# A change to a kernel

A Trainium2 kernel in Tile for eight cores. Each change is traced through the code before it is run; then its result is given, and at the end why.

## The inputs

From the reference program:

~~~python
kernel_name = 'mk_decoder_postln_d1_seqx_r4_8b5b1a'
~~~

The reference program's inputs, by name, type and shape, before any split over the cores:

~~~text
x: bfloat16 [16, 256, 256]
ctx_768: bfloat16 [16, 256, 192]
L0_attn_mu_k: bfloat16 [256]
L0_attn_mu_v: bfloat16 [256]
L0_attn_mu_r: bfloat16 [256]
L0_attn_Wk: bfloat16 [256, 256]
L0_attn_Wv: bfloat16 [256, 256]
L0_attn_Wr: bfloat16 [256, 256]
L0_attn_W_out: bfloat16 [256, 256]
L0_attn_w: bfloat16 [256]
L0_attn_u: bfloat16 [256]
L0_xattn_Wq: bfloat16 [256, 256]
L0_xattn_bq: bfloat16 [256]
L0_xattn_Wk: bfloat16 [192, 256]
L0_xattn_bk: bfloat16 [256]
L0_xattn_Wv: bfloat16 [192, 256]
L0_xattn_bv: bfloat16 [256]
L0_xattn_Wo: bfloat16 [256, 256]
L0_xattn_bo: bfloat16 [256]
L0_ffn_w_gate: bfloat16 [16, 256]
L0_ffn_w1_e: bfloat16 [16, 128, 256]
L0_ffn_w3_e: bfloat16 [16, 128, 256]
L0_ffn_w2_e: bfloat16 [16, 256, 128]
L0_ffn_w1_s: bfloat16 [256, 256]
L0_ffn_w3_s: bfloat16 [256, 256]
L0_ffn_w2_s: bfloat16 [256, 256]
~~~

## The kernel

This version passes the check below. Parts that the changes do not touch are left out, as marked.

~~~python
from contextlib import ExitStack
import concourse.bass as bass
import concourse.tile as tile
from concourse import mybir
from concourse.libnrt import PhysicalAddress, logical_to_physical_core_id
from concourse.masks import make_identity
BF = mybir.dt.bfloat16
F32 = mybir.dt.float32
ALU = mybir.AluOpType
ACTF = mybir.ActivationFunctionType
AX = mybir.AxisListType
CORES = ("core_a", "core_b", "hbm")
POOL, PE, ACT, DVE = (mybir.EngineType.Pool, mybir.EngineType.PE, mybir.EngineType.Activation, mybir.EngineType.DVE)
# ... lines 14 to 21 left out
def kernel(tc, ins, outs):
# ... lines 23 to 25 left out
    I = {k.replace("L0_", ""): v[tuple(slice(None) for _ in v.shape)] for k, v in ins.items()}
    with ExitStack() as es:
        con = es.enter_context(tc.sbuf_pool(name="con", bufs=1))
        wk = es.enter_context(tc.sbuf_pool(name="wk", bufs=2))
# ... lines 30 to 34 left out
        kM = con.tile([128, 2, 8, 512], BF, name="kM")
        vaug = con.tile([128, 4, 16, 17], BF, name="vaug")
        low = con.tile([128, 4, 4], F32, name="low")
        upp = con.tile([128, 4, 4], F32, name="upp")
        with tc.manual_schedule(engines={POOL}):
            for m, n in enumerate(("attn_mu_k", "attn_mu_v", "attn_mu_r", "attn_w", "attn_u")):
# ... lines 41 to 43 left out
                nc.gpsimd.dma_start(out=vec[m:m + 1, :], in_=I[n].unsqueeze(0))
            nc.gpsimd.memset(vaug[:, :, :, 16:17], 1.0)
            nc.gpsimd.memset(low[:], 0.0)
            nc.gpsimd.memset(upp[:], 0.0)
            for i in range(4):
                if i > 0:
                    nc.gpsimd.memset(low[:, i, 0:i], 1.0)
                if i < 3:
                    nc.gpsimd.memset(upp[:, i, i + 1:4], 1.0)
            nc.gpsimd.memset(kM[:].rearrange("p c h k -> p (c h k)").bitcast(F32), 0.0)
        wz = con.tile([128, 512], BF, name="wz")
        nc.vector.memset(wz[:], 0.0)
# ... lines 56 to 58 left out
        for m, n in enumerate(("attn_Wk", "attn_Wv", "attn_Wr", "attn_W_out")):
            (nc.scalar, nc.sync)[m % 2].dma_start(out=wa[:, m], in_=I[n].rearrange("(o p) d -> p o d", p=128))
        for m, n in enumerate(("xattn_bq", "xattn_bk", "xattn_bv")):
            nc.sync.dma_start(out=vec[5 + m:6 + m, :], in_=I[n].unsqueeze(0))
# ... lines 63 to 77 left out
            nc.sync.dma_start(out=we2[:, e], in_=I["ffn_w2_e"][e].rearrange("(o p) f -> p o f", p=128))
        for t, n in ((wqx, "xattn_Wq"), (wox, "xattn_Wo")):
            nc.sync.dma_start(out=t[:], in_=I[n].rearrange("(c p) d -> p c d", p=128))
        wg = con.tile([16, 256], BF, name="wg")
        nc.sync.dma_start(out=wg[:], in_=I["ffn_w_gate"][:, :])
        bo = con.tile([1, 256], BF, name="bo")
        nc.sync.dma_start(out=bo[:], in_=I["xattn_bo"].unsqueeze(0))
        wsh = con.tile([128, 3, 2, 256], BF, name="wsh")
        for m, n in enumerate(("ffn_w1_s", "ffn_w3_s", "ffn_w2_s")):
            nc.sync.dma_start(out=wsh[:, m], in_=I[n].rearrange("(o p) d -> p o d", p=128))
        mine = con.tile([128, 1536], BF, name="mine")
        wall = con.tile([128, 8, 1536], BF, name="wall")
        xs = con.tile([128, 2, 8, 2, 2, 16], BF, name="xs")
        xr = con.tile([128, 2, 8, 2, 2, 16], BF, name="xr")
        ysend = con.tile([128, 4, 256], BF, name="ysend")
        gat = con.tile([128, 4, 8, 256], BF, name="gat")
        xT = con.tile([128, 2, 32, 16], BF, name="xT")
        EK = con.tile([128, 2, 2, 2, 16, 17], BF, name="EK")
        nc.vector.memset(EK[:].rearrange("p h c k b t -> p (h c k b) t")[:, :, 0:1], 0.0)
        m01 = con.tile([128, 32, 17], BF, name="m01")
        nc.vector.memset(m01[:], 1.0)
        nc.vector.memset(m01[:, :, 0:1], 0.0)
        mhalf = con.tile([128, 1], F32, name="mhalf")
        nc.vector.memset(mhalf[:], -0.5)
        eb = con.tile([128, 16], F32, name="eb")
        nc.vector.memset(eb[:], 2.718281828459045)
        epsb = con.tile([128, 1], F32, name="epsb")
        nc.vector.memset(epsb[:], 1e-5)
        ones = con.tile([1, 128], BF, name="ones")
        nc.vector.memset(ones[:], 1.0)
        cc = es.enter_context(tc.collective(
            replica_groups=G, shared_outs=[wall[:], xr[:], gat[:]], sems=7))
        vT = con.tile([128, 2, 16], F32, name="vT")
        omu = con.tile([128, 2, 3], F32, name="omu")
        dec = con.tile([128, 2, 3], F32, name="dec")
        wT = con.tile([128, 3, 2, 256], BF, name="wT")
        w1 = con.tile([128, 3, 2, 256], BF, name="w1")
        w2 = con.tile([128, 3, 2, 256], BF, name="w2")
        wo = con.tile([128, 2, 256], BF, name="wo")
        amask = con.tile([128, 2, 544], F32, name="amask")
        S = con.tile([128, 2, 2, 544], F32, name="S")
        O = con.tile([128, 2, 2, 2, 256], BF, name="O")
        E = con.tile([128, 2, 512], F32, name="E")
        sgr = con.tile([128, 2, 512], BF, name="sgr")
        D = con.tile([128, 2, 512], F32, name="D")
        rd = con.tile([128, 2, 512], BF, name="rd")
        ns = con.tile([128, 2, 512], BF, name="ns")
        y = con.tile([128, 2, 2, 256], BF, name="y")
        ctxT = con.tile([128, 2, 512], BF, name="ctxT")
        wsT = con.tile([128, 3, 2, 256], BF, name="wsT")
        wgT = con.tile([128, 2, 16], BF, name="wgT")
        bvb = con.tile([128, 2], BF, name="bvb")
        bor = con.tile([1, 256], BF, name="bor")
        bqs = con.tile([128, 2], F32, name="bqs")
        kb = con.tile([128, 2, 512], BF, name="kb")
        def stat(p):
            mv = wk.tile([128, 2], F32, name="mv", tag="mv", bufs=6)
            st = wk.tile([128, 6], F32, name="st", tag="st", bufs=4)
            nc.vector.bn_stats(out=st[:], in_=p)
            nc.vector.bn_aggr(out=mv[:], in_=st[:])
            return mv
        def rstd(mv):
            rs = wk.tile([128, 1], F32, name="rs", tag="rs", bufs=6)
            nc.vector.tensor_scalar(out=rs[:], in0=mv[:, 1:2], scalar1=1e-5, scalar2=None, op0=ALU.add)
            nc.gpsimd.tensor_tensor(out=rs[:], in0=rs[:], in1=mhalf[:], op=ALU.pow)
            return rs
        def normalise(dst, p, mv, rs):
            nc.vector.tensor_scalar(out=dst, in0=p, scalar1=mv[:, 0:1], scalar2=rs[:], op0=ALU.subtract, op1=ALU.mult)
        es.enter_context(tc.manual_schedule(engines={PE}))
        with tc.psum_pool(name="psA", bufs=1) as ps, tc.manual_schedule(engines={ACT, DVE, POOL}):
            def trt(dt=BF):
                return ps.tile([128, 512 if dt == F32 else 1024], dt, name="tr", tag="tr", bufs=2)
            def mmt():
                return ps.tile([128, 512], F32, name="mm", tag="mm", bufs=6)
            p = mmt()
            for _ in range(10):
                nc.tensor.matmul(p[:], lhsT=wz[:, 0:128], rhs=wz[:], start=True, stop=True)
            for c in range(2):
                t = trt()
                for i in range(4):
# ... lines 158 to 174 stand in the diff
            for m in range(3):
                for d in range(2):
                    nc.vector.tensor_scalar(out=w1[:, m, d], in0=wT[:, m, d], scalar1=vT[:, d, m:m + 1], scalar2=None, op0=ALU.mult)
                    nc.vector.tensor_scalar(out=w2[:, m, d], in0=wT[:, m, d], scalar1=omu[:, d, m:m + 1], scalar2=None, op0=ALU.mult)
            for c in range(2):
                nc.vector.tensor_scalar(out=amask[:, c], in0=m01[:].rearrange("p b t -> p (b t)"), scalar1=dec[:, c, 1:2], scalar2=None, op0=ALU.mult)
            pkvr = [[], []]
            def proj(h):
                for m in range(3):
                    p = mmt()
                    pkvr[h].append(p)
                    for c in range(2):
                        pc = p[:, c * 256:(c + 1) * 256].rearrange("p (b t) -> p b t", t=16)
                        for d, w in ((0, w1), (0, w2), (1, w2), (1, w1)):
# ... lines 189 to 199 stand in the diff
                nc.vector.tensor_tensor(out=EK[:, h, c, 1, :, 1:17], in0=pkvr[h][1][:, c * 256:(c + 1) * 256].rearrange("p (b t) -> p b t", t=16),
                                        in1=EK[:, h, c, 0, :, 1:17], op=ALU.mult)
            def scan(h, c):
                nc.vector.tensor_tensor_scan(out=S[:, h, c], data0=amask[:, c], data1=EK[:, h, c].rearrange("p k b t -> p (k b t)"),
                                             initial=0.0, op0=ALU.mult, op1=ALU.add)
            def outs_(h, c):
# ... lines 206 to 217 stand in the diff
            def wout(h):
                for i in range(2):
                    p = mmt()
                    po[h].append(p)
                    q = p[:, 0:256]
                    for c in range(2):
                        nc.tensor.matmul(q, lhsT=y[:, h, c, i * 128:(i + 1) * 128], rhs=wo[:, c], start=c == 0, stop=False)
                    for c in range(2):
                        nc.tensor.matmul(q[:, c * 128:(c + 1) * 128], lhsT=xT[:, c, h * 16 + i * 8:h * 16 + i * 8 + 8].rearrange("p b t -> p (b t)"), rhs=ident[:], start=False, stop=c == 1)
            def ln1_stat(h):
                mv = wk.tile([128, 2, 2], F32, name="mv2", tag="mv2", bufs=2)
                rs = wk.tile([128, 2], F32, name="rs2", tag="rs2", bufs=2)
                sts = [wk.tile([128, 6], F32, name="st2", tag="st2", bufs=4) for _ in range(2)]
                for i in range(2):
                    nc.vector.bn_stats(out=sts[i][:], in_=po[h][i][:, 0:256])
                for i in range(2):
                    nc.vector.bn_aggr(out=mv[:, i], in_=sts[i][:])
                nc.scalar.activation(out=rs[:], in_=mv[:, :, 1], func=ACTF.Ln, bias=epsb[:])
                nc.scalar.activation(out=rs[:], in_=rs[:], func=ACTF.Exp, scale=-0.5)
                ln1[h] = (mv, rs)
            def ln1_norm(h):
                mv, rs = ln1[h]
                nb = wk.tile([128, 1], F32, name="nb", tag="nb", bufs=2)
                nc.vector.scalar_tensor_tensor(out=nb[:], in0=mv[:, 1, 0:1], scalar=-1.0, in1=rs[:, 1:2], op0=ALU.mult, op1=ALU.mult)
                nc.scalar.activation(out=x1[:, h, 1], in_=po[h][1][:, 0:256], func=ACTF.Identity, scale=rs[:, 1:2], bias=nb[:])
                nc.vector.tensor_scalar(out=x1[:, h, 0], in0=po[h][0][:, 0:256], scalar1=mv[:, 0, 0:1], scalar2=rs[:, 0:1], op0=ALU.subtract, op1=ALU.mult)
            def x1_send(h):
                ts = [trt(), trt()]
                for i in range(2):
                    for c in range(2):
                        nc.tensor.transpose(ts[i][:, c * 128:(c + 1) * 128], x1[:, h, i, c * 128:(c + 1) * 128], ident[:])
                for i in range(2):
                    eng = nc.scalar.copy if i else nc.vector.tensor_copy
                    eng(out=xs[:, h].rearrange("p s t c b -> p c (s t) b")[:, :, :, i * 8:(i + 1) * 8],
                        in_=ts[i][:, 0:256].rearrange("p (c b t) -> p c t b", c=2, t=16))
                cc.remote_dma_broadcast_einops(
                    xr[:, h].rearrange("p r t c b -> p r (t c b)"), xs[:, h].rearrange("p s t c b -> p s (t c b)"),
                    remote_sem=cc.sems[1 + h], rearrange="R p S f -> S p R f")
            def w_out_T():
                t = trt()
                for d in range(2):
                    for o in range(2):
                        nc.tensor.transpose(t[:, d * 256 + o * 128:d * 256 + (o + 1) * 128], wa[:, 3, o, d * 128:(d + 1) * 128], ident[:])
                nc.scalar.copy(out=wo[:].rearrange("p c d -> p (c d)"), in_=t[:, 0:512])
            def ctx_T():
                for n, w in ((0, 128), (1, 64)):
                    t = trt()
                    for k in range(4):
                        nc.tensor.transpose(t[0:w, k * 128:(k + 1) * 128], ctx[:, k, n * 128:n * 128 + w], ident[:])
                    nc.scalar.copy(out=ctxT[0:w, n], in_=t[0:w, 0:512])
            def k_proj():
                for c in range(2):
                    p = trt(F32)
                    nc.tensor.matmul(p[:], lhsT=wkx[:, 0, c * 128:(c + 1) * 128], rhs=ctxT[:, 0], start=True, stop=False)
# ... lines 272 to 278 stand in the diff
                    k = k2 * 2 + j
                    nc.tensor.matmul(p[:, j * 256:(j + 1) * 256], lhsT=ctxT[:, 0, k * 128:(k + 1) * 128], rhs=wvx[:, 0], start=True, stop=False)
                    nc.tensor.matmul(p[:, j * 256:(j + 1) * 256], lhsT=ctxT[0:64, 1, k * 128:(k + 1) * 128], rhs=wvx[0:64, 1], start=False, stop=True)
                nc.scalar.copy(out=vaug[:, k2 * 2:k2 * 2 + 2, :, 0:16].rearrange("p k h d -> p (k h) d"), in_=p[:].rearrange("p (h d) -> p h d", d=16))
            def experts_T(e):
                t = trt()
                for k in range(2):
                    nc.tensor.transpose(t[:, k * 128:(k + 1) * 128], we1[:, e, k * 128:(k + 1) * 128], ident[:])
                    nc.tensor.transpose(t[:, 256 + k * 128:256 + (k + 1) * 128], we3[:, e, k * 128:(k + 1) * 128], ident[:])
                    nc.tensor.transpose(t[:, 512 + k * 128:512 + (k + 1) * 128], we2[:, e, k], ident[:])
                nc.scalar.copy(out=mine[:, e * 768:(e + 1) * 768], in_=t[:, 0:768])
            def bias_row():
                nc.vector.tensor_copy(out=bvb[:], in_=vT[:, :, 7])
                nc.vector.tensor_scalar(out=bqs[:], in0=vT[:, :, 5], scalar1=0.25, scalar2=None, op0=ALU.mult)
                p = trt(F32)
                for c in range(2):
                    nc.tensor.matmul(p[0:1, 0:256], lhsT=bvb[:, c:c + 1], rhs=wox[:, c], start=c == 0, stop=c == 1)
                nc.vector.tensor_tensor(out=bor[:], in0=p[0:1, 0:256], in1=bo[:], op=ALU.add)
            def shared_T():
                for m in range(3):
                    t = trt()
                    for k in range(2):
                        for o in range(2):
                            nc.tensor.transpose(t[:, k * 256 + o * 128:k * 256 + (o + 1) * 128], wsh[:, m, o, k * 128:(k + 1) * 128], ident[:])
                    nc.scalar.copy(out=wsT[:, m].rearrange("p k f -> p (k f)"), in_=t[:, 0:512])
                t = trt()
                for c in range(2):
# ... lines 306 to 345 stand in the diff
        cc.wait_inc(cc.sems[1], 16, acquire=[xr[:, 0]])
        cc.wait_inc(cc.sems[2], 16, acquire=[xr[:, 1]])
        qT = con.tile([128, 2, 2, 256], BF, name="qT")
        on = con.tile([128, 4, 256], BF, name="on")
        oT = con.tile([128, 4, 2, 128], BF, name="oT")
        x2 = con.tile([128, 4, 256], BF, name="x2")
        x2T = con.tile([128, 4, 2, 128], BF, name="x2T")
        xcp = con.tile([128, 2, 2, 256], BF, name="xcp")
        rec = con.tile([128, 4, 16], F32, name="rec")
        wB = con.tile([128, 4, 16, 128], BF, name="wB")
        ez = con.tile([128, 4, 16], F32, name="ez")
        comb = con.tile([128, 4, 16], BF, name="comb")
        o_ = out.rearrange("(r t) (h p) d -> t h p r d", t=2, p=128)
        with tc.psum_pool(name="psX", bufs=1, reuse_waits="tile") as ps:
            def bank2():
                return ps.tile([128, 2, 512], F32, name="b2", tag="b2", bufs=2)
            def bank1():
                return ps.tile([128, 512], F32, name="b1", tag="b1", bufs=2)
            def misc(dt=F32):
                return ps.tile([128, 512 if dt == F32 else 1024], dt, name="misc", tag="misc", bufs=2)
            for b in range(2):
                pq = bank2()
                for c in range(2):
                    for k in range(2):
                        nc.tensor.matmul(pq[:, c, 0:256].rearrange("p (r h q) -> p r h q", r=8, h=2), lhsT=wqx[:, k, c * 128:(c + 1) * 128],
                                         rhs=xr[:, :, :, b, k, :].rearrange("p h r q -> p r h q"), start=k == 0, stop=k == 1)
                nc.vector.tensor_scalar(out=qT[:, 0, b], in0=pq[:, 0, 0:256], scalar1=0.25, scalar2=bqs[:, 0:1], op0=ALU.mult, op1=ALU.add)
                nc.scalar.activation(out=qT[:, 1, b], in_=pq[:, 1, 0:256], func=ACTF.Identity, scale=0.25, bias=bqs[:, 1:2])
            for b in range(2):
                for c in range(2):
                    nc.gpsimd.tensor_copy(out=xcp[:, b, c, :].rearrange("p (r h q) -> p r h q", r=8, h=2),
                                          in_=xr[:, :, :, b, c, :].rearrange("p h r q -> p r h q"))
            opt, ptt, accs = {}, {}, {}
            def scores(n):
                u, c, g = n // 4, n % 4 // 2, n % 2
                b, qt = u // 2, u % 2
                sc = bank2()
                for i in range(4):
                    for kt in range(2):
                        nc.tensor.matmul(sc[:, i // 2, (i % 2) * 256 + kt * 128:(i % 2) * 256 + (kt + 1) * 128],
                                         lhsT=kM[:, c, 4 * g + i, b * 256 + kt * 128:b * 256 + (kt + 1) * 128],
                                         rhs=qT[:, c, b, qt * 128:(qt + 1) * 128], start=True, stop=True)
                pt = wk.tile([128, 4, 2, 128], BF, name="pt", tag="pt", bufs=4)
                nc.scalar.activation(out=pt[:].rearrange("p i k q -> p (i k q)"), in_=sc[:].rearrange("p a q -> p (a q)"), func=ACTF.Exp)
                ptt[n] = pt
            def pv(n):
                u, c, g = n // 4, n % 4 // 2, n % 2
                if n % 4 == 0:
                    opt[u] = bank1()
                op = opt[u][:, 0:272].rearrange("p (h d) -> p h d", d=17)
                for i in range(4):
                    hh = c * 8 + 4 * g + i
                    for kt in range(2):
                        nc.tensor.matmul(op[:, hh, :], lhsT=ptt[n][:, i, kt, :], rhs=vaug[:, u // 2 * 2 + kt, hh, :], start=kt == 0, stop=kt == 1)
                if n % 4 == 3:
                    nc.vector.reciprocal(out=rec[:, u], in_=op[:, :, 16])
                    nc.vector.tensor_tensor(out=on[:, u].rearrange("p (h d) -> p h d", d=16), in0=op[:, :, 0:16],
                                            in1=rec[:, u].unsqueeze(2).to_broadcast([128, 16, 16]), op=ALU.mult)
            def post_a(u):
                t = misc(BF)
                for c in range(2):
                    nc.tensor.transpose(t[:, c * 128:(c + 1) * 128], on[:, u, c * 128:(c + 1) * 128], ident[:])
                nc.vector.tensor_copy(out=oT[:, u].rearrange("p c q -> p (c q)"), in_=t[:, 0:256])
            def post_b(u):
                b, qt = u // 2, u % 2
                p = misc()
                q = p[:, 0:256]
                for c in range(2):
                    nc.tensor.matmul(q, lhsT=oT[:, u, c], rhs=wox[:, c], start=c == 0, stop=False)
                for c in range(2):
                    nc.tensor.matmul(q[:, c * 128:(c + 1) * 128], lhsT=xcp[:, b, c, qt * 128:(qt + 1) * 128], rhs=ident[:], start=False, stop=False)
                nc.tensor.matmul(q, lhsT=ones[:], rhs=bor[:], start=False, stop=True)
                mv = stat(q)
                normalise(x2[:, u], q, mv, rstd(mv))
            def post_c(u):
                t = misc(BF)
# ... lines 422 to 470 stand in the diff
                nc.tensor.transpose(t[0:16, 0:128], comb[:, u], ident[:])
                cT = wk.tile([16, 128], BF, name="cT", tag="cT", bufs=2)
                nc.vector.tensor_copy(out=cT[:], in_=t[0:16, 0:128])
                cTs[u] = cT
                if u:
                    cD = nc.dram_tensor(f"cD{u}", [16, 128], BF)
                    nc.sync.dma_start(out=cD[:, :], in_=cT[:])
                    nc.sync.dma_start(out=wB[:, u], in_=cD[:, :].unsqueeze(0).to_broadcast([128, 16, 128]))
            def gate_c(u, q):
                p = misc()
                for i in range(4):
                    e = 4 * q + i
                    nc.tensor.matmul(p[:, i * 128:(i + 1) * 128], lhsT=ident[0:16, e:e + 1].to_broadcast([16, 128]), rhs=cTs[u][:], start=True, stop=True)
                nc.vector.tensor_copy(out=wB[:, u, 4 * q:4 * q + 4].rearrange("p e q -> p (e q)"), in_=p[:])
            hs = {}
            def up(u, q):
                n = 2 if q < 0 else 4
                gu = bank2()
                for m in range(2):
                    for i in range(n):
                        for k in range(2):
                            if q < 0:
                                l = wsT[:, m, k, i * 128:(i + 1) * 128]
                            else:
# ... lines 495 to 510 stand in the diff
                    nc.tensor.matmul(accs[u][:, 0:256], lhsT=ident[:], rhs=x2[:, u], start=True, stop=False)
# ... lines 512 to 520 stand in the diff
                    nc.sync.dma_start(out=o_[u // 2, u % 2], in_=gat[:, u])
# ... lines 522 to 533 stand in the diff
                if n > 0:
# ... lines 535 to 549 stand in the diff
~~~

## The check

Each version is built for the chip and then run in the instruction-level simulator with its race detector on. The run must end, and the outputs must be finite and agree with the reference within bounds. A version can fail by a data race, a semaphore race, a deadlock, NaN or inf, wrong values, a read of memory that it has not written, or a refusal by the build. The simulator fills memory that was never written with NaN and refuses most reads of bytes that still belong to an earlier tile. Tile gives a tile its slot at its first write; tiles of one tag take their slots in the order in which the code first writes them, while other ready work may be reordered; a deadlock over slots is found when the kernel is built. The race detector takes semaphore waits and drains, with what follows from them, as order. Queue order serves between TensorE's matmuls and transposes, except in the row-tile case below; on another engine it does not order a compute instruction's write after an earlier compute instruction's read, whatever the distance. It also counts as data races, when nothing orders them, two engines on one PSUM bank and 32-partition quadrant, reads included; two matmuls from different row tiles of one tiling mode into one bank and quadrant; and two Pool instructions in which different Q7 cores both read or both write the same 16 partitions, the cores being counted from each operand's start partition. A wait on an engine's compute instruction covers its earlier compute instructions. Most reads of SBUF or PSUM bytes last written under another tensor's name are refused, padding included.

## Change 1, to the kernel above

~~~diff
--- before.py
+++ after.py
@@ -158,17 +158,23 @@
                     nc.tensor.transpose(t[:, i * 128:(i + 1) * 128], xin[:, i, c * 128:(c + 1) * 128], ident[:])
                 eng = nc.vector.tensor_copy if c else nc.scalar.copy
                 eng(out=xT[:, c].rearrange("p (b i) t -> p i t b", i=4), in_=t[:, 0:512].rearrange("p (i t b) -> p i t b", i=4, t=16))
-            for m in range(3):
+            def w_T(m):
                 t = trt()
                 for d in range(2):
                     for o in range(2):
                         nc.tensor.transpose(t[:, d * 256 + o * 128:d * 256 + (o + 1) * 128], wa[:, m, o, d * 128:(d + 1) * 128], ident[:])
                 nc.scalar.copy(out=wT[:, m].rearrange("p d f -> p (d f)"), in_=t[:, 0:512])
+            w_T(0)
             t = trt()
             for c in range(2):
                 nc.tensor.transpose(t[:, c * 16:(c + 1) * 16], vec[:, c * 128:(c + 1) * 128], ident[0:16, 0:16])
             nc.vector.tensor_copy(out=vT[:], in_=t[:, 0:32].rearrange("p (c v) -> p c v", c=2))
             nc.vector.tensor_scalar(out=omu[:], in0=vT[:, :, 0:3], scalar1=-1.0, scalar2=1.0, op0=ALU.mult, op1=ALU.add)
+            w_T(1)
+            w_T(2)
+            p = mmt()
+            for _ in range(5):
+                nc.tensor.matmul(p[:], lhsT=wz[:, 0:128], rhs=wz[:], start=True, stop=True)
             nc.scalar.activation(out=dec[:, :, 0], in_=vT[:, :, 3], func=ACTF.Exp)
             nc.scalar.activation(out=dec[:, :, 1], in_=dec[:, :, 0], func=ACTF.Exp, scale=-1.0)
             nc.scalar.activation(out=dec[:, :, 2], in_=vT[:, :, 4], func=ACTF.Exp)
@@ -189,11 +195,11 @@
                             prev = w is w2
                             nc.tensor.matmul(pc[:, :, 1:16] if prev else pc, lhsT=w[:, m, d, c * 128:(c + 1) * 128],
                                              rhs=xT[:, d, h * 16:(h + 1) * 16, 0:15 if prev else 16], start=d == 0 and not prev, stop=d == 1 and not prev)
-            def exps(h):
-                pk, pv, pr = pkvr[h]
-                for c in range(2):
-                    nc.scalar.activation(out=EK[:, h, c, 0, :, 1:17], in_=pk[:, c * 256:(c + 1) * 256].rearrange("p (b t) -> p b t", t=16), func=ACTF.Exp)
-                nc.scalar.activation(out=E[:, h], in_=pr[:], func=ACTF.Exp, scale=-1.0)
+            def exp_k(h):
+                for c in range(2):
+                    nc.scalar.activation(out=EK[:, h, c, 0, :, 1:17], in_=pkvr[h][0][:, c * 256:(c + 1) * 256].rearrange("p (b t) -> p b t", t=16), func=ACTF.Exp)
+            def sig_r(h):
+                nc.scalar.activation(out=E[:, h], in_=pkvr[h][2][:], func=ACTF.Exp, scale=-1.0)
                 nc.scalar.activation(out=E[:, h], in_=E[:, h], func=ACTF.Ln, bias=1.0)
                 nc.scalar.activation(out=sgr[:, h], in_=E[:, h], func=ACTF.Exp, scale=-1.0)
             def ekv(h, c):
@@ -206,12 +212,14 @@
                 nc.vector.scalar_tensor_tensor(
                     out=O[:, h, c].rearrange("p k (b t) -> p (k b) t", t=16), in0=EK[:, h, c].rearrange("p k b t -> p (k b) t")[:, :, 1:17],
                     scalar=dec[:, c, 2:3], in1=S[:, h, c].rearrange("p (kb t) -> p kb t", t=17)[:, :, 0:16], op0=ALU.mult, op1=ALU.add)
-            def ratio(h):
-                nc.gpsimd.tensor_tensor(out=ns[:, h].rearrange("p (c f) -> p c f", c=2), in0=O[:, h, :, 1], in1=sgr[:, h].rearrange("p (c f) -> p c f", c=2), op=ALU.mult)
-                nc.scalar.activation(out=D[:, h].rearrange("p (c f) -> p c f", c=2), in_=O[:, h, :, 0], func=ACTF.Ln)
-                nc.scalar.activation(out=rd[:, h], in_=D[:, h], func=ACTF.Exp, scale=-1.0)
-            def yy(h):
-                nc.vector.tensor_tensor(out=y[:, h].rearrange("p c f -> p (c f)"), in0=ns[:, h], in1=rd[:, h], op=ALU.mult)
+            def ratio(h, c):
+                f = slice(c * 256, (c + 1) * 256)
+                nc.gpsimd.tensor_tensor(out=ns[:, h, f], in0=O[:, h, c, 1], in1=sgr[:, h, f], op=ALU.mult)
+                nc.scalar.activation(out=D[:, h, f], in_=O[:, h, c, 0], func=ACTF.Ln)
+                nc.scalar.activation(out=rd[:, h, f], in_=D[:, h, f], func=ACTF.Exp, scale=-1.0)
+            def yy(h, c):
+                f = slice(c * 256, (c + 1) * 256)
+                nc.vector.tensor_tensor(out=y[:, h, c], in0=ns[:, h, f], in1=rd[:, h, f], op=ALU.mult)
             po = [[], []]
             ln1 = [[], []]
             x1 = con.tile([128, 2, 2, 256], BF, name="x1")
@@ -272,7 +280,7 @@
                     nc.tensor.matmul(p[:], lhsT=wkx[0:64, 1, c * 128:(c + 1) * 128], rhs=ctxT[0:64, 1], start=False, stop=True)
                     nc.scalar.activation(out=kb[:, c], in_=p[:], func=ACTF.Identity, bias=vT[:, c, 6:7])
                 for hh in range(8):
-                    nc.sync.dma_start(out=kM[16 * hh:16 * hh + 16, :, hh, :], in_=kb[16 * hh:16 * hh + 16])
+                    (nc.sync, nc.gpsimd)[hh % 2].dma_start(out=kM[16 * hh:16 * hh + 16, :, hh, :], in_=kb[16 * hh:16 * hh + 16])
             def v_proj(k2):
                 p = trt(F32)
                 for j in range(2):
@@ -306,40 +314,46 @@
                     nc.tensor.transpose(t[:, c * 16:(c + 1) * 16], wg[:, c * 128:(c + 1) * 128], ident[0:16, 0:16])
                 nc.scalar.copy(out=wgT[:].rearrange("p c e -> p (c e)"), in_=t[:, 0:32])
             proj(0)
-            exps(0)
+            exp_k(0)
             ekv(0, 0)
             proj(1)
             scan(0, 0)
+            sig_r(0)
             ekv(0, 1)
             outs_(0, 0)
             scan(0, 1)
+            exp_k(1)
+            ratio(0, 0)
+            outs_(0, 1)
+            ekv(1, 0)
+            ratio(0, 1)
+            sig_r(1)
             w_out_T()
             ctx_T()
-            outs_(0, 1)
-            exps(1)
-            ratio(0)
+            scan(1, 0)
+            ekv(1, 1)
+            yy(0, 0)
+            yy(0, 1)
+            outs_(1, 0)
+            wout(0)
+            scan(1, 1)
             k_proj()
-            ekv(1, 0)
-            scan(1, 0)
+            ln1_stat(0)
+            ratio(1, 0)
+            outs_(1, 1)
+            ln1_norm(0)
+            ratio(1, 1)
+            x1_send(0)
+            yy(1, 0)
+            yy(1, 1)
             v_proj(0)
             v_proj(1)
-            yy(0)
-            wout(0)
-            outs_(1, 0)
-            ekv(1, 1)
-            ln1_stat(0)
-            scan(1, 1)
-            ln1_norm(0)
-            x1_send(0)
-            outs_(1, 1)
-            ratio(1)
+            wout(1)
+            ln1_stat(1)
+            bias_row()
+            ln1_norm(1)
             experts_T(0)
             experts_T(1)
-            yy(1)
-            wout(1)
-            ln1_stat(1)
-            ln1_norm(1)
-            bias_row()
             x1_send(1)
             cc.remote_dma_broadcast_einops(wall[:], mine[:], remote_sem=cc.sems[0], repeat="R p f -> S p R f")
             shared_T()
@@ -422,49 +436,46 @@
                 for c in range(2):
                     nc.tensor.transpose(t[:, c * 128:(c + 1) * 128], x2[:, u, c * 128:(c + 1) * 128], ident[:])
                 nc.vector.tensor_copy(out=x2T[:, u].rearrange("p c q -> p (c q)"), in_=t[:, 0:256])
-            def gate_a(u):
+            def gate_z(u):
                 z = misc()
                 for c in range(2):
                     nc.tensor.matmul(z[:, 0:16], lhsT=x2T[:, u, c], rhs=wgT[:, c], start=c == 0, stop=c == 1)
-                if u < 3:
+                if u < 2:
                     nc.scalar.activation(out=ez[:, u], in_=z[:, 0:16], func=ACTF.Exp, scale=-1.0)
                 else:
                     nc.vector.tensor_scalar(out=ez[:, u], in0=z[:, 0:16], scalar1=-1.0, scalar2=None, op0=ALU.mult)
                     nc.gpsimd.tensor_tensor(out=ez[:, u], in0=eb[:], in1=ez[:, u], op=ALU.pow)
+            def gate_a(u):
                 def tmp(shape, name):
                     return wk.tile(shape, F32, name=name, tag=name, bufs=3)
-                s = tmp([128, 16], "s")
-                nc.vector.tensor_scalar(out=ez[:, u], in0=ez[:, u], scalar1=1.0, scalar2=None, op0=ALU.add)
-                nc.vector.reciprocal(out=s[:], in_=ez[:, u])
+                V = nc.vector
+                s, hi, lo, h3, gs = tmp([128, 16], "s"), tmp([128, 4, 2], "hi"), tmp([128, 4, 2], "lo"), tmp([128, 4, 3], "h3"), tmp([128, 4], "gs")
+                df, bt, rank, msd, rp = tmp([128, 4, 4], "df"), tmp([128, 4, 8], "bt"), tmp([128, 4], "rank"), tmp([128, 20], "msd"), tmp([128, 20], "rp")
+                top, ws, sel = tmp([128, 8], "top"), tmp([128, 1], "ws"), tmp([128, 16], "sel")
                 s4 = s[:].rearrange("p (g e) -> p g e", e=4)
-                hi, lo = tmp([128, 4, 2], "hi"), tmp([128, 4, 2], "lo")
-                nc.vector.tensor_tensor(out=hi[:], in0=s4[:, :, 0:2], in1=s4[:, :, 2:4], op=ALU.max)
-                nc.vector.tensor_tensor(out=lo[:], in0=s4[:, :, 0:2], in1=s4[:, :, 2:4], op=ALU.min)
-                h3 = tmp([128, 4, 3], "h3")
-                nc.vector.tensor_tensor(out=h3[:, :, 0:2], in0=hi[:], in1=lo[:], op=ALU.add)
-                nc.vector.tensor_tensor(out=h3[:, :, 2], in0=hi[:, :, 0], in1=hi[:, :, 1], op=ALU.add)
-                gs = tmp([128, 4], "gs")
-                nc.vector.tensor_reduce(out=gs[:], in_=h3[:], axis=AX.X, op=ALU.max)
-                df = tmp([128, 4, 4], "df")
-                nc.vector.tensor_tensor(out=df[:], in0=gs[:].unsqueeze(1).to_broadcast([128, 4, 4]), in1=gs[:].unsqueeze(2).to_broadcast([128, 4, 4]), op=ALU.subtract)
-                bt = tmp([128, 4, 8], "bt")
-                nc.vector.scalar_tensor_tensor(out=bt[:, :, 0:4], in0=df[:], scalar=0.0, in1=low[:], op0=ALU.is_ge, op1=ALU.mult)
-                nc.vector.scalar_tensor_tensor(out=bt[:, :, 4:8], in0=df[:], scalar=0.0, in1=upp[:], op0=ALU.is_gt, op1=ALU.mult)
-                rank = tmp([128, 4], "rank")
-                nc.vector.tensor_reduce(out=rank[:], in_=bt[:], axis=AX.X, op=ALU.add)
-                msd, rp, top = tmp([128, 20], "msd"), tmp([128, 20], "rp"), tmp([128, 8], "top")
-                nc.vector.memset(msd[:, 16:20], 2.0)
-                nc.vector.scalar_tensor_tensor(out=msd[:, 0:16].rearrange("p (g e) -> p g e", e=4), in0=rank[:].unsqueeze(2).to_broadcast([128, 4, 4]),
-                                               scalar=1.5, in1=s4, op0=ALU.is_lt, op1=ALU.mult)
-                nc.vector.max(out=top[:], in_=msd[:])
-                nc.vector.match_replace(out=rp[:], in_to_replace=top[:], in_values=msd[:], imm_value=-1.0)
-                ws = tmp([128, 1], "ws")
-                nc.vector.tensor_reduce(out=ws[:], in_=top[:, 4:8], axis=AX.X, op=ALU.add)
-                nc.vector.tensor_scalar(out=ws[:], in0=ws[:], scalar1=1e-6, scalar2=None, op0=ALU.add)
-                nc.vector.reciprocal(out=ws[:], in_=ws[:])
-                sel = tmp([128, 16], "sel")
-                nc.vector.scalar_tensor_tensor(out=sel[:], in0=rp[:, 0:16], scalar=0.0, in1=s[:], op0=ALU.is_lt, op1=ALU.mult)
-                nc.vector.tensor_scalar(out=comb[:, u], in0=sel[:], scalar1=ws[:], scalar2=None, op0=ALU.mult)
+                return [
+                    lambda: V.memset(msd[:, 16:20], 2.0),
+                    lambda: V.tensor_scalar(out=ez[:, u], in0=ez[:, u], scalar1=1.0, scalar2=None, op0=ALU.add),
+                    lambda: V.reciprocal(out=s[:], in_=ez[:, u]),
+                    lambda: V.tensor_tensor(out=hi[:], in0=s4[:, :, 0:2], in1=s4[:, :, 2:4], op=ALU.max),
+                    lambda: V.tensor_tensor(out=lo[:], in0=s4[:, :, 0:2], in1=s4[:, :, 2:4], op=ALU.min),
+                    lambda: V.tensor_tensor(out=h3[:, :, 2], in0=hi[:, :, 0], in1=hi[:, :, 1], op=ALU.add),
+                    lambda: V.tensor_tensor(out=h3[:, :, 0:2], in0=hi[:], in1=lo[:], op=ALU.add),
+                    lambda: V.tensor_reduce(out=gs[:], in_=h3[:], axis=AX.X, op=ALU.max),
+                    lambda: V.tensor_tensor(out=df[:], in0=gs[:].unsqueeze(1).to_broadcast([128, 4, 4]), in1=gs[:].unsqueeze(2).to_broadcast([128, 4, 4]), op=ALU.subtract),
+                    lambda: V.scalar_tensor_tensor(out=bt[:, :, 0:4], in0=df[:], scalar=0.0, in1=low[:], op0=ALU.is_ge, op1=ALU.mult),
+                    lambda: V.scalar_tensor_tensor(out=bt[:, :, 4:8], in0=df[:], scalar=0.0, in1=upp[:], op0=ALU.is_gt, op1=ALU.mult),
+                    lambda: V.tensor_reduce(out=rank[:], in_=bt[:], axis=AX.X, op=ALU.add),
+                    lambda: V.scalar_tensor_tensor(out=msd[:, 0:16].rearrange("p (g e) -> p g e", e=4), in0=rank[:].unsqueeze(2).to_broadcast([128, 4, 4]),
+                                                   scalar=1.5, in1=s4, op0=ALU.is_lt, op1=ALU.mult),
+                    lambda: V.max(out=top[:], in_=msd[:]),
+                    lambda: V.tensor_reduce(out=ws[:], in_=top[:, 4:8], axis=AX.X, op=ALU.add),
+                    lambda: V.match_replace(out=rp[:], in_to_replace=top[:], in_values=msd[:], imm_value=-1.0),
+                    lambda: V.tensor_scalar(out=ws[:], in0=ws[:], scalar1=1e-6, scalar2=None, op0=ALU.add),
+                    lambda: V.scalar_tensor_tensor(out=sel[:], in0=rp[:, 0:16], scalar=0.0, in1=s[:], op0=ALU.is_lt, op1=ALU.mult),
+                    lambda: V.reciprocal(out=ws[:], in_=ws[:]),
+                    lambda: V.tensor_scalar(out=comb[:, u], in0=sel[:], scalar1=ws[:], scalar2=None, op0=ALU.mult),
+                ]
             cTs = {}
             def gate_b(u):
                 t = misc(BF)
@@ -495,16 +506,20 @@
                                 r, o = 2 * q + i // 2, i % 2 * 768 + m * 256 + k * 128
                                 l = wall[:, r, o:o + 128]
                             nc.tensor.matmul(gu[:, m, i * 128:(i + 1) * 128], lhsT=l, rhs=x2T[:, u, k], start=k == 0, stop=k == 1)
-                w = n * 128
+                return gu
+            def act(u, q, gu):
+                w = 256 if q < 0 else 512
                 sg = wk.tile([128, 512], BF, name="sg", tag="sg", bufs=3)
                 nc.scalar.activation(out=sg[:, 0:w], in_=gu[:, 0, 0:w], func=ACTF.Silu)
-                if q >= 0:
-                    sw = wk.tile([128, 512], BF, name="sw", tag="sw", bufs=3)
-                    nc.vector.tensor_tensor(out=sw[:], in0=sg[:], in1=wB[:, u, 4 * q:4 * q + 4].rearrange("p e q -> p (e q)"), op=ALU.mult)
-                    sg = sw
                 h = wk.tile([128, 512], BF, name="h", tag="h", bufs=3)
-                nc.vector.tensor_tensor(out=h[:, 0:w], in0=gu[:, 1, 0:w], in1=sg[:, 0:w], op=ALU.mult)
                 hs[u, q] = h
+                if q < 0:
+                    nc.vector.tensor_tensor(out=h[:, 0:w], in0=gu[:, 1, 0:w], in1=sg[:, 0:w], op=ALU.mult)
+                    return
+                uw = wk.tile([128, 512], BF, name="uw", tag="uw", bufs=3)
+                nc.vector.tensor_tensor(out=uw[:], in0=gu[:, 1], in1=wB[:, u, 4 * q:4 * q + 4].rearrange("p e q -> p (e q)"), op=ALU.mult)
+                pop(2)
+                nc.vector.tensor_tensor(out=h[:], in0=uw[:], in1=sg[:], op=ALU.mult)
             def down(u, q):
                 if q < 0:
                     accs[u] = bank1()
@@ -512,9 +527,7 @@
                 for i in range(2 if q < 0 else 4):
                     w2t = wsT[:, 2, i] if q < 0 else wall[:, 2 * q + i // 2, i % 2 * 768 + 512:i % 2 * 768 + 768]
                     nc.tensor.matmul(accs[u][:, 0:256], lhsT=hs[u, q][:, i * 128:(i + 1) * 128], rhs=w2t, start=False, stop=q == 3 and i == 3)
-            def finish(u):
-                mv = stat(accs[u][:, 0:256])
-                normalise(ysend[:, u], accs[u][:, 0:256], mv, rstd(mv))
+            def send(u):
                 cc.remote_dma_broadcast_einops(gat[:, u], ysend[:, u], remote_sem=cc.sems[3 + u], repeat="R p f -> S p R f")
                 cc.wait_inc(cc.sems[3 + u], 16, acquire=[gat[:, u]])
                 if u < 3:
@@ -522,12 +535,26 @@
                 else:
                     for j in range(2):
                         (nc.sync, nc.scalar)[j].dma_start(out=o_[u // 2, u % 2, :, j * 4:(j + 1) * 4], in_=gat[:, u, j * 4:(j + 1) * 4])
-            side = {}
-            for u in range(4):
-                for f, at in ((post_a, (5, 9, 13, 17)), (post_b, (6, 10, 14, 18)), (post_c, (9, 13, 17, 20)), (gate_a, (10, 14, 18, 21)), (gate_b, (15, 18, 20, 24))):
-                    side.setdefault(at[u], []).append((f, u))
-            main = [("s", n) for n in range(16)]
-            ffn = [(u, q) for u in range(4) for q in range(-1, 4)]
+            def finish(u):
+                v = {}
+                def a():
+                    v["mv"] = stat(accs[u][:, 0:256])
+                    v["rs"] = rstd(v["mv"])
+                def b():
+                    normalise(ysend[:, u], accs[u][:, 0:256], v["mv"], v["rs"])
+                    send(u)
+                return [a, lambda: None, lambda: None, lambda: None, b] if u < 3 else [a, b]
+            queue = []
+            def pop(k):
+                for _ in range(k):
+                    if queue:
+                        queue.pop(0)()
+            side, side2 = {}, {}
+            for f, at in ((post_a, (5, 9, 13)), (post_b, (6, 10, 14)), (post_c, (9, 13)), (gate_z, (10, 14))):
+                for u, n in enumerate(at):
+                    side.setdefault(n, []).append((f, u))
+            for n, f, u in ((0, post_c, 2), (0, post_a, 3), (1, gate_z, 2), (1, post_b, 3), (2, gate_b, 1), (4, post_c, 3), (5, gate_z, 3)):
+                side2.setdefault(n, []).append((f, u))
             for n in range(17):
                 if n < 16:
                     scores(n)
@@ -535,15 +562,31 @@
                     pv(n - 1)
                 for f, u in side.get(n, []):
                     f(u)
+                    if f is gate_z:
+                        for g in gate_a(u):
+                            g()
+                if n == 15:
+                    gate_b(0)
             for q in range(4):
                 gate_c(0, q)
             cc.wait_inc(cc.sems[0], 16, acquire=[wall[:]])
-            for n in range(len(ffn) + 1):
-                if n < len(ffn):
-                    up(*ffn[n])
-                if n > 0:
-                    down(*ffn[n - 1])
-                    if ffn[n - 1][1] == 3:
-                        finish(ffn[n - 1][0])
-                for f, u in side.get(17 + n, []):
-                    f(u)
+            ffn = [(0, -1), (1, -1)] + [(u, q) for u in range(2) for q in range(4)]
+            ffn += [(2, -1), (3, -1)] + [(u, q) for u in range(2, 4) for q in range(4)]
+            ready = []
+            with tc.manual_schedule(engines={DVE}):
+                for n in range(len(ffn) + 1):
+                    if n < len(ffn):
+                        gu = up(*ffn[n])
+                        act(*ffn[n], gu)
+                    if n > 0:
+                        down(*ffn[n - 1])
+                        if ffn[n - 1][1] == 3:
+                            queue[0:0] = finish(ffn[n - 1][0])
+                    for f, u in side2.get(n, []):
+                        f(u)
+                    if ready:
+                        gate_b(ready.pop())
+                    if n in (3, 7):
+                        u = 2 if n == 3 else 3
+                        queue += gate_a(u) + [lambda u=u: ready.append(u)]
+                    pop(3 if n < len(ffn) else 9)
~~~

### Trace

1. The hunks, in order:
   - `w_T(m)` splits the weight transposes (tag `tr`), and a second warm-up tile (tag `mm`) is added.
   - `exps` becomes `exp_k` and `sig_r` (`EK`, `E`, `sgr`).
   - `ratio` and `yy` gain a `c` index over `ns`, `D`, `rd` and `y`.
   - Half of the `kM` copies move to the Pool queue.
   - The attention phase is reordered.
   - The gate becomes `gate_z` plus a list of lambdas over the wk tags.
   - `act` splits from `up`; `uw` replaces `sw`.
   - `finish` becomes a list, with `queue` and `pop`.
   - `side`/`side2` are remade and `ffn` interleaves two units. DVE becomes manual there, and `accs` keeps tag `b1`.

2. `w_T`. Does anything read `wT`, `vT` or `omu` before its write? `w_T(0)`, the `vec` transpose with `vT` and `omu`, then `w_T(1)` and `w_T(2)` all precede the `w1`/`w2` loop. Every `tr` tile is read by a copy right after its transposes, so two slots turn over.

3. Tag `mm`, six slots, first writes in order: warm 1, warm 2, proj(0) k, v, r (3 to 5), proj(1) k, v, r (6 to 8), wout(0) (9, 10), wout(1) (11, 12). Could a slot wait on a reader traced later, with ACT, DVE, POOL and PE all manual?
   - Tiles 7 and 8 need the warm tiles, which have no readers.
   - Tile 9 can take the slot of k of half 0, read by `exp_k(0)`. Tile 10 can take that of v, read by `ekv(0, 0)` and `ekv(0, 1)`. Tile 11 can take that of r, read by `sig_r(0)`. Tile 12 can take that of k of half 1, read by `exp_k(1)`.

   All those readers are traced before the corresponding `wout`, so no cycle forms.

4. Producers in the new attention order, half 0: `exp_k(0)`, `ekv(0,0)`, `scan(0,0)`, `sig_r(0)`, `ekv(0,1)`, `outs_(0,0)`, `scan(0,1)`, `ratio(0,0)`, `outs_(0,1)`, `ratio(0,1)`, `yy(0,·)`, `wout(0)`. `w_out_T` precedes `wout(0)`, so `wo` is written. Half 1: `exp_k(1)`, `ekv(1,0)`, `sig_r(1)`, `scan(1,0)`, `ekv(1,1)`, `outs_(1,0)`, `scan(1,1)`, `ratio(1,0)`, `outs_(1,1)`, `ratio(1,1)`, `yy(1,·)`, `wout(1)`. Each read follows its write. The slice `f` is 256 columns, matching `O[:, h, c, 1]` and `y[:, h, c]`. `ns` on GpSimd reads and writes SBUF only, which the PSUM ban in the Trainium skill (PSUM) leaves legal.

5. `kM` copies. Does a Pool-issued DMA overtake the Pool memset of `kM`, or block Pool in a cycle? Both accesses are on one tile, so Tile adds the wait; the eight copies cover disjoint 16-partition rows. Pool waits on `kb`, whose ACT writes follow `wout(0)` on PE, which needs `ns` from `ratio(0,·)`, already earlier on Pool. Only `ratio(1,·)` comes later, and `kb` does not need it. There is no transpose or cast, so either queue type serves.

6. Gate lambdas. Does late binding of `u` matter? `u` is a parameter of `gate_a`, and the appended lambda binds `u=u`. `msd[:, 16:20]` is set by the first lambda and `msd[:, 0:16]` before `V.max`. `ws` is written before its add and reciprocal, and `rp` before `sel`. There are 20 entries, plus the ready marker. Three buffers per tag serve four units; unit 3 reuses unit 0's slots, finished long before.

7. Queue by hand. `ffn` indices: 0, 1 are the shared parts of units 0 and 1; 2 to 5 are unit 0; 6 to 9 are unit 1; 10, 11 are shared parts; 12 to 15 are unit 2; 16 to 19 are unit 3.
   - n=3: `gate_a(2)` is queued, 3 popped. n=4: 8. n=5: 13.
   - n=6: 2 more (15), then `finish(0)` goes in front and `a` plus two blanks pop.
   - n=7: a blank and `b`, then unit 2 to 18.
   - n=8: two in `act` (20), then the marker and two of unit 3.
   - n=9: `gate_b(2)`.

   `wB[:, 2]` is first read at n=12, so its DMA is traced earlier.
   - Unit 3: 7 after n=9. At n=10 and n=11, `act` with `q < 0` pops none. n=10 gives three of `finish(1)`; n=11 gives a blank, `b` and one gate entry (8).
   - n=12: 13. n=13: 18. n=14: 20, then the marker. n=15: `gate_b(3)`.

   `act(3, 0)` at n=16 reads `wB[:, 3]` afterwards, so the margin is one trip yet holds in trace order.

8. Tag `b1`, two slots. `accs[0]` at n=1 and `accs[1]` at n=2 follow `opt[2]` and `opt[3]`, whose reciprocal and multiply are already traced. Does `accs[2]` at n=11 wait on a reader not yet traced? `accs[0]` was last read by `b` at n=7. `accs[3]` at n=12 needs `accs[1]`, last read by `b` popped at n=11. Inside n=12, `down(3, -1)` comes after that pop, so it closes. `finish(2)` goes in at n=16 and its `b` pops at n=17; n=20 pops 9 and empties `[a, b]`.

9. Tags `b2`, `misc`, `h`. `up(n)` reuses the bank pair of n-2, whose `act` is traced. `h` of n reuses n-3, whose `down` ran at n-2. `misc` tiles at n=0 to 5 and at `gate_b` have their DVE reader directly behind. Popped entries between `uw` and `h` depend on DVE, Pool or an already traced `down`, so manual DVE cannot stall on later PE work.

10. PSUM sharing. ACT reads `gu[:, 0]` while DVE may now read `gu[:, 1]` without waiting for the Silu. 512 fp32 is 2 KiB, so these are two banks. The Trainium skill (PSUM) raises a collision only for one bank and quadrant. `accs[0]` and `accs[1]` accumulate interleaved, and its zero region is a single bank, so the first matmul of one does not clear the other.

11. Side tables. `post_c(2)` n=0, `gate_z(2)` n=1; `post_a(3)` 0, `post_b(3)` 1, `post_c(3)` 4, `gate_z(3)` 5, then `gate_a(3)` at 7. `x2T` for units 2 and 3 precedes `up` at 10 and 11. `gate_b(0)` at n=15 precedes `gate_c`; `gate_b(1)` at 2 precedes its read at 6.

12. Values and space. `uw` takes the buffers `sw` had. Multiplying up by the gate before the Silu factor changes only a bf16 rounding. Sends stay in unit order with `sems[3 + u]`, so each wait meets the same increment.

13. No fault is found. The riskiest access is the reuse of `accs[1]`'s slot by `accs[3]` under manual DVE order, closed by `pop(3 if n < len(ffn) else 9)` at n=11, which traces `b` before `down(3, -1)`. A pass is the forecast; the remainder of doubt lies in the Pool-issued copies and in lines left out.

Verdict before the run: it passes the check (chance of passing: 82 in 100).

### Result

The version passed the check.

## Why change 1 passed

A near version produced NaN or inf:

~~~text
concourse.bass_interp.WorkerFailure: Worker process crashed during simulation: 1 (exit code 1), 2 (exit code 1), 3 (exit code 1), 4 (exit code 1), 5 (exit code 1), 6 (exit code 1), 7 (exit code 1), 8 (exit code 1)
Worker 1 raised bass_rust.NonfiniteError: misc_1523 has 2048 nan elements, 100%
(The other workers' errors are in this exception's `raised`, and on stderr.)
~~~

From that version to this one:

~~~diff
--- before.py
+++ after.py
@@ -554,5 +554,5 @@
                 for u, n in enumerate(at):
                     side.setdefault(n, []).append((f, u))
-            for n, f, u in ((0, post_c, 2), (0, post_a, 3), (1, gate_z, 2), (1, post_b, 3), (2, gate_b, 1), (4, post_c, 3), (5, gate_z, 3), (8, gate_b, 2), (13, gate_b, 3)):
+            for n, f, u in ((0, post_c, 2), (0, post_a, 3), (1, gate_z, 2), (1, post_b, 3), (2, gate_b, 1), (4, post_c, 3), (5, gate_z, 3)):
                 side2.setdefault(n, []).append((f, u))
             for n in range(17):
@@ -573,4 +573,5 @@
             ffn = [(0, -1), (1, -1)] + [(u, q) for u in range(2) for q in range(4)]
             ffn += [(2, -1), (3, -1)] + [(u, q) for u in range(2, 4) for q in range(4)]
+            ready = []
             with tc.manual_schedule(engines={DVE}):
                 for n in range(len(ffn) + 1):
@@ -584,5 +585,8 @@
                     for f, u in side2.get(n, []):
                         f(u)
-                    if n in (3, 8):
-                        queue += gate_a(2 if n == 3 else 3)
+                    if ready:
+                        gate_b(ready.pop())
+                    if n in (3, 7):
+                        u = 2 if n == 3 else 3
+                        queue += gate_a(u) + [lambda u=u: ready.append(u)]
                     pop(3 if n < len(ffn) else 9)
~~~

The place most easily broken is `gate_b(3)`, which transposes `comb[:, u]`. The last of `gate_a`'s 20 queued lambdas is what writes it. Tile orders a read only after writes already traced, so `gate_b` must be traced after that lambda. This rule comes from the code and the checker's NaN fill.

This version queues `lambda u=u: ready.append(u)` behind the 20 and calls `gate_b` for units 2 and 3 only when `ready` is non-empty. Unit 3's 20th entry pops inside `act` at n=14, the marker pops at that trip's end, and `gate_b(3)` runs at n=15. `wB[:, 3]` is first read at n=16.

The near version fixed `(13, gate_b, 3)` and queued `gate_a(3)` at n=8. Its pops by trip end were:
- 3 at n=8 and 8 at n=9;
- still 8 at n=10, where `finish(1)` went in front;
- 9 at n=11 and 14 at n=12.

Two more popped in `act` at n=13, so 16 had run when `gate_b(3)` was traced. The four left included the `comb` write. Its `gate_b(2)` at n=8 was just in time, since all 20 had popped.

The message fits: `t[0:16, 0:128]` is 2048 elements, and all were NaN. The `z[:, 0:16]` of `gate_z` has as many elements, but its lines are the same in both versions. The message names only `misc_1523`; the count gives the unit, because `gate_b(0)`, `gate_b(1)` and `gate_b(2)` were traced after their `comb` writes and only `gate_b(3)` was not.

The trace in hindsight. Step 7 decided it: its recount is right, with `gate_b(2)` at n=9 and `gate_b(3)` at n=15, each after its marker.

Two steps are false in wording.
- Step 2, "Every `tr` tile is read by a copy right after its transposes": in `k_proj` matmuls fill it and an Identity activation reads it, and `bias_row` reads it with an add.
- Step 5, "Only `ratio(1,·)` comes later": Pool also has the `xcp` copies and the `ALU.pow` instructions later. `kb` needs none of them.

Step 13 ranked the `accs[1]` slot as riskiest, while the near run broke at `comb`. The pass settles step 13's doubts about the Pool-issued copies and the left-out lines for the check; the chip was not run.

To carry over. When instructions are emitted from a queue drained by counted pops, count the pops, including trips that pop none and entries put in front, and check that every consumer is traced after its producer has popped.
